# A change to a kernel

A Trainium2 kernel in Tile for eight cores. Each change is traced through the code before it is run; then its result is given, and at the end why.

## The inputs

From the reference program:

~~~python
kernel_name = 'mk_xattn_seq_d1_seqx_r4_edb9d5'
~~~

The reference program's inputs, by name, type and shape, before any split over the cores:

~~~text
x: bfloat16 [8, 256, 256]
ctx_1024: bfloat16 [8, 256, 256]
mask_BxSxS2_fk0: bfloat16 [8, 256, 256]
L0_xattn_Wq: bfloat16 [256, 256]
L0_xattn_bq: bfloat16 [256]
L0_xattn_Wk: bfloat16 [256, 256]
L0_xattn_bk: bfloat16 [256]
L0_xattn_Wv: bfloat16 [256, 256]
L0_xattn_bv: bfloat16 [256]
L0_xattn_Wo: bfloat16 [256, 256]
L0_xattn_bo: bfloat16 [256]
L0_xattn_Wg: bfloat16 [256, 256]
L0_xattn_bg: bfloat16 [256]
L0_xattn_W1: bfloat16 [1024, 256]
L0_xattn_b1: bfloat16 [1024]
L0_xattn_W2: bfloat16 [256, 1024]
L0_xattn_b2: bfloat16 [256]
L0_xattn_g1: bfloat16 [256]
L0_xattn_be1: bfloat16 [256]
L0_xattn_g2: bfloat16 [256]
L0_xattn_be2: bfloat16 [256]
~~~

## The kernel

This version passes the check below.

~~~python
from contextlib import ExitStack
import concourse.bass as bass
import concourse.tile as tile
from concourse import mybir
from concourse.masks import make_identity
from concourse.libnrt import CoreAddress, get_dma_mask_from_physical
from concourse.replica_groups import logical_to_physical_core_id
F32 = mybir.dt.float32
BF = mybir.dt.bfloat16
ACT = mybir.ActivationFunctionType
ALU = mybir.AluOpType
ENG = mybir.EngineType
PFX = "L0_xattn_"
GROUPS = [list(range(8))]
LOW, MIN_RC, MAX_RC = 1.0e-34, 1.0e-34, 1.0e33
SHIFT = -74.0
def mask_to_rank0(rank):
    return get_dma_mask_from_physical(logical_to_physical_core_id(rank, 0), logical_to_physical_core_id(0, 0))
def input_shard_spec():
    b = (("core_a", "core_b", "hbm"), None, None)
    return {"x": b, "ctx_1024": b, "mask_BxSxS2_fk0": b}
def kernel(tc, ins, outs):
    nc = tc.nc
    out = outs[0]
    W = {k: ins[PFX + k] for k in ("Wq", "bq", "Wk", "bk", "Wv", "bv", "Wo", "bo", "Wg", "bg", "W1", "b1", "W2", "b2", "g1", "be1", "g2", "be2")}
    with ExitStack() as st:
        cp = st.enter_context(tc.sbuf_pool(name="const", bufs=1))
        wk = st.enter_context(tc.sbuf_pool(name="work", bufs=2))
        pp = st.enter_context(tc.sbuf_pool(name="pexp", bufs=4))
        ps = st.enter_context(tc.psum_pool(name="ps", bufs=1))
        res = cp.tile([128, 2, 256], BF, name="res")
        with tc.manual_schedule(engines={ENG.Pool, ENG.PE, ENG.Activation, ENG.DVE}):
            last, good, redo = compute(nc, tc, ins, W, cp, wk, pp, ps, res)
        tc.hold_ready_signals(GROUPS, behind=last.ins)
        res2 = cp.tile([128, 2, 256], BF, name="res2")
        ok = nc.values_load(good[0:1, 0:1], min_val=0, max_val=1)
        with tc.If(ok < 1):
            redo(res2)
        fine = nc.values_load(good[0:1, 0:1], engines=(ENG.Pool, ENG.SP), min_val=0, max_val=1)
        with tc.If(fine < 1):
            nc.sync.dma_start(out=res[:], in_=res2[:])
        every = [cp.tile([128, 8, 256], BF, name=f"every{s}") for s in range(2)]
        n_inc = sum(bin(mask_to_rank0(r)).count("1") for r in range(1, 8))
        with tc.collective(replica_groups=GROUPS, shared_outs=[e[:] for e in every], sems=2) as cc:
            for s in range(2):
                for arm in tc.SwitchCoreId([ENG.Pool, ENG.SP], n=512):
                    rank = arm.logical % 8
                    if rank == 0:
                        if s == 0:
                            cc.wait_entry_barrier(synchronizes=[e[:] for e in every])
                        nc.sync.dma_start(out=out[0, s * 128:(s + 1) * 128, :], in_=res[:, s, :])
                        cc.wait_inc(cc.sems[s], n_inc, acquire=[every[s][:]])
                        nc.sync.dma_start(out=out[1:8, s * 128:(s + 1) * 128, :].rearrange("b p d -> p b d"), in_=every[s][:, 1:8, :])
                    else:
                        base = arm.logical - rank
                        tp = logical_to_physical_core_id(base, arm.node_id_4)
                        tgt = CoreAddress.from_physical(tp)
                        cc.remote_dma(every[s][:, rank, :], res[:, s, :], remote_sem=cc.sems[s], pid=tgt.pnc, routing_id=tgt.rid,
                                      dma_engine_mask=get_dma_mask_from_physical(arm.pa.phys, tp))
def compute(nc, tc, ins, W, cp, wk, pp, ps, res):
    V, A, P, T = nc.vector, nc.scalar, nc.gpsimd, nc.tensor
    mm = T.matmul
    x_sb = cp.tile([128, 2, 256], BF, name="x_sb")
    nc.sync.dma_start(out=x_sb[:, 0, :], in_=ins["x"][0, :128, :])
    A.dma_start(out=x_sb[:, 1, :], in_=ins["x"][0, 128:, :])
    m_sb = cp.tile([128, 2, 256], BF, name="m_sb")
    nc.sync.dma_start(out=m_sb[:], in_=ins["mask_BxSxS2_fk0"][0].rearrange("(s p) t -> p s t", p=128))
    A.preload_act_table_set("natural_log_exp_and_others")
    WT = {}
    for n, src, kk, oo in (("Wq", W["Wq"][:, :], 2, 256), ("Wk", W["Wk"][:, :], 2, 256), ("Wv", W["Wv"][:, :], 2, 256), ("Wo", W["Wo"][:, :], 2, 256),
                           ("ctx", ins["ctx_1024"][0], 2, 256), ("Wg", W["Wg"][:, :], 2, 256), ("W1", W["W1"][:, :], 2, 1024), ("W2", W["W2"][:, :], 8, 256)):
        WT[n] = cp.tile([128, kk, oo], BF, name=n + "T")
        nc.sync.dma_start_transpose(out=WT[n][:], in_=src)
    count = [0]
    def bank(i, shape, dt, name):
        count[0] += 1
        return ps.tile(shape, dt, name=f"{name}_{count[0]}", offset=2048 * i)
    z = cp.tile([128, 128], BF, name="z")
    V.memset(z[:], 0.0)
    def keep_busy(n, b=0, w=4):
        wps = bank(b, [128, w, 128], F32, "wps")
        for _ in range(n):
            mm(wps[:], lhsT=z[:], rhs=z[:, None, :].to_broadcast([128, w, 128]), start=True, stop=True)
    keep_busy(6)
    keep_busy(1, 0, 2)
    ident = cp.tile([128, 128], BF, name="ident")
    iot = cp.tile([128, 8], mybir.dt.int32, name="iot")
    P.iota(iot[:], pattern=[[-16, 8]], base=0, channel_multiplier=1)
    make_identity(nc, ident[:])
    par = [cp.tile([6 - 2 * g, 128], BF, name=f"par{g}") for g in range(2)]
    bt = cp.tile([128, 1792], BF, name="bt")
    V.memset(bt[:], 0.0)
    BO = {"bv": 0, "bo": 256, "b2": 512, "b1": 768}
    rows = {"g1": (0, 0), "be1": (0, 2), "bq": (0, 4), "g2": (1, 0), "be2": (1, 2)}
    def load_par(n):
        g, r = rows[n]
        P.dma_start(out=par[g][r:r + 2, :], in_=W[n][:].rearrange("(k p) -> k p", p=128))
    def load_bias(n):
        P.dma_start(out=bt[0:1, BO[n]:BO[n] + W[n].shape[0]], in_=W[n][:].rearrange("(o d) -> o d", o=1))
    va = cp.tile([128, 2, 16, 17], BF, name="va")
    for n in ("g1", "be1", "bq"):
        load_par(n)
    load_bias("bv")
    load_bias("bo")
    P.dma_start(out=bt[1:2, 256:512], in_=W["bg"][:].rearrange("(o d) -> o d", o=1))
    load_par("g2")
    load_par("be2")
    load_bias("b1")
    load_bias("b2")
    P.memset(va[:, :, :, 16:17], 1.0)
    low = cp.tile([128, 16, 17], BF, name="low")
    P.memset(low[:], 0.0)
    P.memset(low[0:1, :, 16:17], LOW)
    big = cp.tile([128, 128], BF, name="big")
    mneg = cp.tile([128, 2, 256], BF, name="mneg")
    P.tensor_scalar(big[:], ident[:], 4.0e9, None, op0=ALU.mult)
    P.tensor_scalar(mneg[:], m_sb[:], -1.0, None, op0=ALU.add)
    pm = cp.tile([128, 8], F32, name="pm")
    ge = cp.tile([128, 8], F32, name="ge")
    V.tensor_scalar(ge[:], iot[:], 0, None, op0=ALU.is_ge)
    V.tensor_scalar(pm[:], iot[:], 15, None, op0=ALU.is_le)
    V.tensor_tensor(pm[:], pm[:], ge[:], op=ALU.mult)
    c_neg1e9 = cp.tile([128, 1], F32, name="c_neg1e9")
    V.memset(c_neg1e9[:], -1.0e9)
    c_eps = cp.tile([128, 1], F32, name="c_eps")
    V.memset(c_eps[:], 1e-5)
    ones = cp.tile([128, 128], BF, name="ones")
    V.memset(ones[:], 1.0)
    pmx = [cp.tile([128, 4, 128], BF, name=f"pmx{i}") for i in range(2)]
    A.activation(pmx[1][:], pm[:, 4:8, None].to_broadcast([128, 4, 128]), ACT.Identity)
    V.tensor_copy(pmx[0][:], pm[:, 0:4, None].to_broadcast([128, 4, 128]))
    sel2 = cp.tile([128, 128], BF, name="sel2")
    def bias(ps, n):
        mm(ps, lhsT=sel2[:], rhs=bt[:, BO[n]:BO[n] + 256], start=True, stop=False)
    def biasT(ps, n, o, first):
        mm(ps, lhsT=bt[:, BO[n] + o:BO[n] + o + 128], rhs=sel2[:, :ps.shape[-1]], start=first, stop=False)
    mv = cp.tile([128, 2, 2], F32, name="mv1")
    st1 = cp.tile([128, 2, 6], F32, name="st1")
    rstd1 = cp.tile([128, 2, 1], F32, name="rstd1")
    def ln1_stats(s):
        V.bn_stats(st1[:, s, :], x_sb[:, s, :])
    def ln1_aggr(s):
        V.bn_aggr(mv[:, s, :], st1[:, s, :])
        A.activation(rstd1[:, s, :], mv[:, s, 1:2], ACT.Ln, bias=c_eps[:], scale=1.0)
        A.activation(rstd1[:, s, :], rstd1[:, s, :], ACT.Exp, scale=-0.5)
    ln1_stats(0)
    V.tensor_scalar(sel2[:], iot[:, 0:1].to_broadcast([128, 128]), 1, None, op0=ALU.is_le)
    ln1_aggr(0)
    ln1_stats(1)
    ln1_aggr(1)
    wT = cp.tile([128, 2, 256], BF, name="wT")
    mT_ps = bank(4, [128, 2, 256], BF, "mT_ps")
    for q in range(2):
        for t in range(2):
            T.transpose(mT_ps[:, t, q * 128:(q + 1) * 128], m_sb[:, q, t * 128:(t + 1) * 128], ident[:])
    w0 = cp.tile([128, 2], BF, name="w0")
    prm = [cp.tile([128, 6 - 2 * g], F32, name=f"prm{g}") for g in range(2)]
    pps = [None, None]
    def tr_prm(g):
        n = par[g].shape[0]
        pps[g] = bank(5 - g, [128, n], BF, "pps")
        T.transpose(pps[g][:], par[g][:], ident[:n, :n])
    def make_prm(g):
        V.tensor_copy(prm[g][:], pps[g][:])
    def col(n, i):
        g, r = rows[n]
        return prm[g][:, r + i:r + i + 1]
    keep_busy(1, 0, 2)
    xh = cp.tile([128, 2, 256], BF, name="xh")
    psT = [[bank(6 - 4 * s + k, [128, 128], BF, "psT") for k in range(2)] for s in range(2)]
    xnT = cp.tile([128, 2, 256], BF, name="xnT")
    qT = cp.tile([128, 2, 256], BF, name="qT")
    kT = cp.tile([128, 2, 256], BF, name="kT")
    qm = cp.tile([128, 2, 16, 128], BF, name="qm")
    def ln1(s):
        V.tensor_scalar(xh[:, s, :], x_sb[:, s, :], mv[:, s, 0:1], rstd1[:, s, :], op0=ALU.subtract, op1=ALU.mult)
        for k in range(2):
            T.transpose(psT[s][k][:], xh[:, s, k * 128:(k + 1) * 128], ident[:])
    def ln1_evac(s):
        A.activation(xnT[:, 0, s * 128:(s + 1) * 128], psT[s][0][:], ACT.Identity, bias=col("be1", 0), scale=col("g1", 0))
        V.tensor_scalar(xnT[:, 1, s * 128:(s + 1) * 128], psT[s][1][:], col("g1", 1), col("be1", 1), op0=ALU.mult, op1=ALU.add)
    def proj(o, n, m, ss=slice(0, 256)):
        for k in range(2):
            mm(o, lhsT=WT[n][:, k, m * 128:(m + 1) * 128], rhs=xnT[:, k, ss], start=(k == 0), stop=(k == 1))
    ln1(0)
    V.tensor_scalar(w0[:], mT_ps[:, :, 0], 1.0, 1.0e-6, op0=ALU.is_ge, op1=ALU.max)
    A.activation(wT[:], mT_ps[:], ACT.Exp, bias=c_neg1e9[:], scale=1.0e9)
    zs = bank(0, [128, 1], F32, "zs")
    xs = bank(1, [128, 2], F32, "xs")
    rz = cp.tile([128, 1], F32, name="rz")
    g1z = cp.tile([128, 2], F32, name="g1z")
    xm = cp.tile([128, 2], BF, name="xm")
    for t in range(2):
        mm(zs[:], lhsT=ones[:], rhs=w0[:, t:t + 1], start=(t == 0), stop=(t == 1))
    tr_prm(0)
    ln1(1)
    make_prm(0)
    for k in range(2):
        for t in range(2):
            mm(xs[:, k:k + 1], lhsT=xh[:, t, k * 128:(k + 1) * 128], rhs=w0[:, t:t + 1], start=(t == 0), stop=(t == 1))
    V.reciprocal(rz[:], zs[:])
    ln1_evac(0)
    V.tensor_scalar(g1z[:], prm[0][:, 0:2], rz[:], -1.0, op0=ALU.mult, op1=ALU.mult)
    ln1_evac(1)
    V.tensor_tensor(g1z[:], xs[:], g1z[:], op=ALU.mult)
    V.tensor_tensor(xm[:], g1z[:], prm[0][:, 2:4], op=ALU.subtract)
    q00 = bank(0, [128, 128], F32, "q")
    q01 = bank(6, [128, 128], F32, "q")
    q1 = bank(7, [128, 256], F32, "q")
    k0 = bank(1, [128, 256], F32, "k")
    k1 = bank(4, [128, 256], F32, "k")
    km = bank(5, [128, 2], F32, "km")
    proj(q00[:], "Wq", 0, slice(0, 128))
    for h in range(0, 4, 2):
        V.scalar_tensor_tensor(qm[:, 0, h:h + 2, :], q00[:, None, :].to_broadcast([128, 2, 128]), col("bq", 0),
                               pm[:, h:h + 2, None].to_broadcast([128, 2, 128]), op0=ALU.add, op1=ALU.mult)
    proj(k0[:], "Wk", 0)
    for m2 in range(2):
        for k in range(2):
            mm(km[:, m2:m2 + 1], lhsT=WT["Wk"][:, k, m2 * 128:(m2 + 1) * 128], rhs=xm[:, k:k + 1], start=(k == 0), stop=(k == 1))
    proj(q01[:], "Wq", 0, slice(128, 256))
    proj(q1[:], "Wq", 1)
    proj(k1[:], "Wk", 1)
    vps = bank(5, [128, 2, 256], F32, "v_")
    def make_v(t):
        bias(vps[:, t, :], "bv")
        for k in range(2):
            mm(vps[:, t, :], lhsT=xnT[:, k, t * 128:(t + 1) * 128], rhs=WT["Wv"][:, k, :], start=False, stop=(k == 1))
    def make_qm(s, h, n, eng=V):
        return eng.tensor_tensor(qm[:, s, h:h + n, :], qT[:, h // 8, None, s * 128:(s + 1) * 128].to_broadcast([128, n, 128]), pmx[h % 8 // 4][:, :n, :], op=ALU.mult)
    nkm = cp.tile([128, 2], F32, name="nkm")
    A.activation(nkm[:], km[:], ACT.Identity)
    A.activation(kT[:, 0, :], k0[:], ACT.Identity, bias=nkm[:, 0:1], scale=1.0)
    A.activation(qT[:, 0, 0:128], q00[:], ACT.Identity, bias=col("bq", 0), scale=1.0)
    A.activation(qT[:, 0, 128:256], q01[:], ACT.Identity, bias=col("bq", 0), scale=1.0)
    V.tensor_scalar(qT[:, 1, :], q1[:], col("bq", 1), None, op0=ALU.add)
    scs, pvs, pw = {}, {}, {}
    ON_PE = (7,)
    def scores(c):
        s, c4 = c // 4, c % 4
        m = c4 // 2
        scs[c] = bank(2 * (c % 2), [128, 2, 512], F32, "sc")
        for t in range(2):
            o = scs[c][:, t, :].rearrange("p (h s) -> p h s", h=4)
            tt = slice(t * 128, (t + 1) * 128)
            if c == 0:
                continue
            mm(o, lhsT=kT[:, m, tt], rhs=qm[:, s, 4 * c4:4 * c4 + 4, :], start=True, stop=(c not in ON_PE))
            if c in ON_PE:
                mm(o, lhsT=mneg[:, s, tt], rhs=big[:, None, :].to_broadcast([128, 4, 128]), start=False, stop=True)
        if c == 0:
            for h in range(0, 4, 2):
                for t in range(2):
                    o = scs[c][:, t, :].rearrange("p (h s) -> p h s", h=4)
                    mm(o[:, h:h + 2, :], lhsT=kT[:, 0, t * 128:(t + 1) * 128], rhs=qm[:, 0, h:h + 2, :], start=True, stop=True)
    def expo(c):
        pw[c] = pp.tile([128, 2, 4, 128], BF, name="p")
        A.activation(pw[c][:].rearrange("p t h s -> p t (h s)"), scs[c][:], ACT.Exp, bias=SHIFT, scale=0.25)
    def mul(c):
        s = c // 4
        if c in ON_PE:
            return
        w = pp.tile([128, 2, 4, 128], BF, name="pw")
        V.tensor_tensor(w[:], pw[c][:], wT[:, :, None, s * 128:(s + 1) * 128].to_broadcast([128, 2, 4, 128]), op=ALU.mult)
        pw[c] = w
    def pv0(s):
        pvs[s] = bank(6 + s, [128, 16, 17], F32, "pv")
        mm(pvs[s][:], lhsT=sel2[:], rhs=low[:], start=True, stop=False)
    def pvm(c):
        s, c4 = c // 4, c % 4
        for j in range(4):
            h = 4 * c4 + j
            for t in range(2):
                mm(pvs[s][:, h, :], lhsT=pw[c][:, t, j, :], rhs=va[:, t, h, :], start=False, stop=(c4 == 3 and j == 3 and t == 1))
    X = [{}, {}]
    def pre(s, half):
        ss = slice(s * 128, (s + 1) * 128)
        if half == 0:
            X[s]["pr"] = bank(4 + s, [128, 256], F32, "pr")
            bias(X[s]["pr"][:], "bo")
            mm(X[s]["pr"][:], lhsT=ident[:], rhs=x_sb[:, s, :], start=False, stop=False)
        else:
            for k in range(2):
                mm(X[s]["pr"][:], lhsT=WT["ctx"][:, k, ss], rhs=WT["Wg"][:, k, :], start=False, stop=False)
    def norm(s):
        o = X[s]["o"] = wk.tile([128, 16, 16], BF, name="o")
        rc = wk.tile([128, 16, 1], F32, name="rc")
        V.reciprocal(rc[:], pvs[s][:, :, 16:17])
        X[s]["rc"] = rc
        V.tensor_tensor(o[:], pvs[s][:, :, 0:16], rc[:].to_broadcast([128, 16, 16]), op=ALU.mult)
    def oT(s):
        oT_ps = X[s]["oT_ps"] = bank(6, [128, 2, 128], BF, "oT_ps")
        of = X[s]["o"][:].rearrange("p h d -> p (h d)")
        for k in range(2):
            T.transpose(oT_ps[:, k, :], of[:, k * 128:(k + 1) * 128], ident[:])
    def oT_evac(s):
        t = X[s]["oT"] = wk.tile([128, 2, 128], BF, name="oT")
        V.tensor_copy(t[:], X[s]["oT_ps"][:])
    def wo(s):
        for k in range(2):
            mm(X[s]["pr"][:], lhsT=X[s]["oT"][:, k, :], rhs=WT["Wo"][:, k, :], start=False, stop=(k == 1))
    def stats(s):
        st6 = wk.tile([128, 6], F32, name="st6")
        V.bn_stats(st6[:], X[s]["pr"][:])
        X[s]["mv"] = wk.tile([128, 2], F32, name="mv2")
        V.bn_aggr(X[s]["mv"][:], st6[:])
    def rstd(s):
        r = X[s]["rstd"] = wk.tile([128, 1], F32, name="rstd")
        A.activation(r[:], X[s]["mv"][:, 1:2], ACT.Ln, bias=c_eps[:], scale=1.0)
        A.activation(r[:], r[:], ACT.Exp, scale=-0.5)
    def t2(s):
        t = X[s]["t2"] = wk.tile([128, 256], F32, name="t2")
        A.activation(t[:], X[s]["pr"][:], ACT.Identity)
    def t2h(s):
        t = X[s]["t2h"] = wk.tile([128, 256], BF, name="t2h")
        V.tensor_scalar(t[:], X[s]["pr"][:], X[s]["mv"][:, 0:1], X[s]["rstd"][:], op0=ALU.subtract, op1=ALU.mult)
    def lT(s):
        X[s]["lT_ps"] = [bank(2 + k, [128, 128], BF, "lT")[:] for k in range(2)]
        for k in range(2):
            T.transpose(X[s]["lT_ps"][k], X[s]["t2h"][:, k * 128:(k + 1) * 128], ident[:])
    def lT_evac(s):
        l = X[s]["lT"] = [wk.tile([128, 128], BF, name=f"lTs{k}") for k in range(2)]
        A.activation(l[0][:], X[s]["lT_ps"][0], ACT.Identity, bias=col("be2", 0), scale=col("g2", 0))
        V.tensor_scalar(l[1][:], X[s]["lT_ps"][1], col("g2", 1), col("be2", 1), op0=ALU.mult, op1=ALU.add)
    def ffn1_bias(s, which=(0, 1)):
        n = X[s]["n"] = 2 if s == 0 else 4
        per = 8 // n
        h = X[s].setdefault("hp", {})
        hT = X[s].setdefault("hT", {})
        for i in which:
            b = (0, 1)[i] if s == 0 else (4, 6, 0, 1)[i]
            h[i] = bank(b, [128, per, 128], F32, "hp")[:]
            hT[i] = wk.tile([128, per, 128], BF, name=f"hT{s}_{i}")
            for j in range(per):
                biasT(h[i][:, j, :], "b1", (i * per + j) * 128, j == 0)
    def ffn1(s, i):
        n = X[s]["n"]
        for j in range(8 // n):
            f = i * 8 // n + j
            for k in range(2):
                mm(X[s]["hp"][i][:, j, :], lhsT=WT["W1"][:, k, f * 128:(f + 1) * 128], rhs=X[s]["lT"][k][:], start=False, stop=(j == 8 // n - 1 and k == 1))
    def relu(s, i, on_act):
        if on_act:
            A.activation(X[s]["hT"][i][:], X[s]["hp"][i], ACT.Relu)
        else:
            V.tensor_scalar(X[s]["hT"][i][:], X[s]["hp"][i], 0.0, None, op0=ALU.max)
    def ffn2_bias(s):
        X[s]["yo"] = bank(7 - 5 * s, [128, 256], F32, "yo")
        bias(X[s]["yo"][:], "b2")
    def ffn2(s, i, last):
        n = X[s]["n"]
        for j in range(8 // n):
            f = i * 8 // n + j
            mm(X[s]["yo"][:], lhsT=X[s]["hT"][i][:, j, :], rhs=WT["W2"][:, f, :], start=False, stop=(j == 8 // n - 1 and last))
    def final(s, res=res):
        V.tensor_tensor(res[:, s, :], X[s]["yo"][:], X[s]["t2"][:], op=ALU.add)
    off = cp.tile([128, 2, 16], BF, name="off")
    good = cp.tile([1, 1], mybir.dt.int32, name="good")
    def check(s):
        r = X[s]["rc"][:].rearrange("p h o -> p (h o)")
        c = wk.tile([128, 16], F32, name="clamped")
        P.tensor_scalar(c[:], r, MIN_RC, MAX_RC, op0=ALU.max, op1=ALU.min)
        P.tensor_tensor(off[:, s, :], c[:], r, op=ALU.subtract)
    def verdict():
        n = bank(7, [1, 32], F32, "n")
        mm(n[:], lhsT=ones[:, 0:1], rhs=off[:].rearrange("p s h -> p (s h)"), start=True, stop=True)
        tot = wk.tile([1, 1], F32, name="tot")
        V.tensor_reduce(tot[:], n[:], axis=mybir.AxisListType.X, op=ALU.add)
        V.tensor_scalar(good[:], tot[:], 0.0, None, op0=ALU.is_equal)
    def redo(res2):
        bk = wk.tile([2, 128], BF, name="bk")
        nc.sync.dma_start(out=bk[:], in_=W["bk"][:].rearrange("(k p) -> k p", p=128))
        bps = bank(0, [128, 2], BF, "bps")
        T.transpose(bps[:], bk[:], ident[:2, :2])
        bkc = wk.tile([128, 2], F32, name="bkc")
        V.tensor_copy(bkc[:], bps[:])
        kf = wk.tile([128, 2, 256], BF, name="kf")
        for m in range(2):
            k_ = bank(1 + m, [128, 256], F32, "kf")
            for k in range(2):
                mm(k_[:], lhsT=WT["Wk"][:, k, m * 128:(m + 1) * 128], rhs=xnT[:, k, :], start=(k == 0), stop=(k == 1))
            V.tensor_scalar(kf[:, m, :], k_[:], bkc[:, m:m + 1], None, op0=ALU.add)
        for s in range(2):
            pvs[s] = bank(7, [128, 16, 17], F32, "pv")
            for c in range(4):
                sc = bank(2 * (c % 2), [128, 4, 256], F32, "scx")
                for j in range(4):
                    h = 4 * c + j
                    mm(sc[:, j, :], lhsT=qm[:, s, h, :], rhs=kf[:, h // 8, :], start=(j % 2 == 0), stop=False)
                for j in range(4):
                    mm(sc[:, j, :], lhsT=big[:], rhs=mneg[:, s, :], start=False, stop=(j % 2 == 1))
                nmax = wk.tile([128, 4], F32, name="nmax")
                V.tensor_reduce(nmax[:], sc[:], axis=mybir.AxisListType.X, op=ALU.max)
                V.tensor_scalar(nmax[:], nmax[:], -0.25, None, op0=ALU.mult)
                p = wk.tile([128, 4, 256], BF, name="pf")
                pT_ps = bank(4 + c % 2, [128, 2, 4, 128], BF, "pT")
                for j in range(4):
                    A.activation(p[:, j, :], sc[:, j, :], ACT.Exp, bias=nmax[:, j:j + 1], scale=0.25)
                    for t in range(2):
                        T.transpose(pT_ps[:, t, j, :], p[:, j, t * 128:(t + 1) * 128], ident[:])
                pw[0] = wk.tile([128, 2, 4, 128], BF, name="pTs")
                V.tensor_copy(pw[0][:], pT_ps[:])
                for j in range(4):
                    h = 4 * c + j
                    for t in range(2):
                        mm(pvs[s][:, h, :], lhsT=pw[0][:, t, j, :], rhs=va[:, t, h, :], start=(h == 0 and t == 0), stop=(h == 15 and t == 1))
            rest(s, res2)
    def rest(s, res2):
        X[s] = {}
        norm(s)
        pre(s, 0)
        pre(s, 1)
        oT(s)
        oT_evac(s)
        wo(s)
        stats(s)
        rstd(s)
        t2(s)
        t2h(s)
        lT(s)
        lT_evac(s)
        n = 2 if s == 0 else 4
        ffn1_bias(s, range(n))
        for i in range(n):
            ffn1(s, i)
            relu(s, i, True)
        ffn2_bias(s)
        for i in range(n):
            ffn2(s, i, i == n - 1)
        final(s, res2)
    scores(0)
    expo(0)
    make_qm(0, 4, 4)
    for h in range(0, 16, 4):
        last = make_qm(1, h, 4, P)
    V.tensor_scalar(kT[:, 1, :], k1[:], nkm[:, 1:2], None, op0=ALU.add)
    scores(1)
    expo(1)
    make_v(0)
    tr_prm(1)
    make_v(1)
    make_qm(0, 8, 4)
    make_qm(0, 12, 4)
    make_prm(1)
    V.tensor_copy(va[:, :, :, 0:16], vps[:].rearrange("p t (h d) -> p t h d", d=16))
    scores(2)
    expo(2)
    mul(0)
    pre(0, 0)
    pv0(0)
    scores(3)
    expo(3)
    pvm(0)
    pre(0, 1)
    mul(1)
    scores(4)
    expo(4)
    pvm(1)
    pre(1, 0)
    mul(2)
    scores(5)
    expo(5)
    pvm(2)
    mul(3)
    pvm(3)
    norm(0)
    check(0)
    scores(6)
    expo(6)
    pv0(1)
    mul(4)
    scores(7)
    expo(7)
    pvm(4)
    mul(5)
    oT(0)
    mul(6)
    oT_evac(0)
    pvm(5)
    pvm(6)
    wo(0)
    pvm(7)
    norm(1)
    check(1)
    stats(0)
    pre(1, 1)
    ffn1_bias(0)
    rstd(0)
    t2(0)
    t2h(0)
    oT(1)
    oT_evac(1)
    lT(0)
    wo(1)
    lT_evac(0)
    stats(1)
    verdict()
    ffn1_bias(1, (0, 1))
    ffn1(0, 0)
    ffn1(0, 1)
    rstd(1)
    t2h(1)
    relu(0, 0, True)
    relu(0, 1, True)
    ffn2_bias(0)
    ffn1_bias(1, (2,))
    lT(1)
    lT_evac(1)
    t2(1)
    ffn2(0, 0, False)
    ffn2(0, 1, True)
    ffn1_bias(1, (3,))
    final(0)
    for i in range(4):
        ffn1(1, i)
        relu(1, i, i % 2 == 1)
        if i == 0:
            ffn2_bias(1)
    for i in range(4):
        ffn2(1, i, i == 3)
    final(1)
    return last, good, redo
~~~

## The check

Each version is built for the chip and then run in the instruction-level simulator with its race detector on. The run must end, and the outputs must be finite and agree with the reference within bounds. A version can fail by a data race, a semaphore race, a deadlock, NaN or inf, wrong values, a read of memory that it has not written, or a refusal by the build. The simulator fills memory that was never written with NaN and refuses most reads of bytes that still belong to an earlier tile. Tile gives a tile its slot at its first write; tiles of one tag take their slots in the order in which the code first writes them, while other ready work may be reordered; a deadlock over slots is found when the kernel is built. The race detector takes semaphore waits and drains, with what follows from them, as order. Queue order serves between TensorE's matmuls and transposes, except in the row-tile case below; on another engine it does not order a compute instruction's write after an earlier compute instruction's read, whatever the distance. It also counts as data races, when nothing orders them, two engines on one PSUM bank and 32-partition quadrant, reads included; two matmuls from different row tiles of one tiling mode into one bank and quadrant; and two Pool instructions in which different Q7 cores both read or both write the same 16 partitions, the cores being counted from each operand's start partition. A wait on an engine's compute instruction covers its earlier compute instructions. Most reads of SBUF or PSUM bytes last written under another tensor's name are refused, padding included.

## Change 1, to the kernel above

~~~diff
--- before.py
+++ after.py
@@ -83,10 +83,6 @@
             mm(wps[:], lhsT=z[:], rhs=z[:, None, :].to_broadcast([128, w, 128]), start=True, stop=True)
     keep_busy(6)
     keep_busy(1, 0, 2)
-    ident = cp.tile([128, 128], BF, name="ident")
-    iot = cp.tile([128, 8], mybir.dt.int32, name="iot")
-    P.iota(iot[:], pattern=[[-16, 8]], base=0, channel_multiplier=1)
-    make_identity(nc, ident[:])
     par = [cp.tile([6 - 2 * g, 128], BF, name=f"par{g}") for g in range(2)]
     bt = cp.tile([128, 1792], BF, name="bt")
     V.memset(bt[:], 0.0)
@@ -97,24 +93,31 @@
         P.dma_start(out=par[g][r:r + 2, :], in_=W[n][:].rearrange("(k p) -> k p", p=128))
     def load_bias(n):
         P.dma_start(out=bt[0:1, BO[n]:BO[n] + W[n].shape[0]], in_=W[n][:].rearrange("(o d) -> o d", o=1))
-    va = cp.tile([128, 2, 16, 17], BF, name="va")
     for n in ("g1", "be1", "bq"):
         load_par(n)
-    load_bias("bv")
-    load_bias("bo")
-    P.dma_start(out=bt[1:2, 256:512], in_=W["bg"][:].rearrange("(o d) -> o d", o=1))
-    load_par("g2")
-    load_par("be2")
-    load_bias("b1")
-    load_bias("b2")
-    P.memset(va[:, :, :, 16:17], 1.0)
+    ident = cp.tile([128, 128], BF, name="ident")
+    iot = cp.tile([128, 8], mybir.dt.int32, name="iot")
+    P.iota(iot[:], pattern=[[-16, 8]], base=0, channel_multiplier=1)
+    make_identity(nc, ident[:])
+    va = cp.tile([128, 2, 16, 17], BF, name="va")
     low = cp.tile([128, 16, 17], BF, name="low")
-    P.memset(low[:], 0.0)
-    P.memset(low[0:1, :, 16:17], LOW)
     big = cp.tile([128, 128], BF, name="big")
-    mneg = cp.tile([128, 2, 256], BF, name="mneg")
-    P.tensor_scalar(big[:], ident[:], 4.0e9, None, op0=ALU.mult)
-    P.tensor_scalar(mneg[:], m_sb[:], -1.0, None, op0=ALU.add)
+    pmx = [cp.tile([128, 4, 128], BF, name=f"pmx{i}") for i in range(2)]
+    def pool_loads(names):
+        for n in names:
+            if n == "bg":
+                P.dma_start(out=bt[1:2, 256:512], in_=W["bg"][:].rearrange("(o d) -> o d", o=1))
+            elif n in rows:
+                load_par(n)
+            else:
+                load_bias(n)
+    def pool_constants():
+        P.memset(va[:, :, :, 16:17], 1.0)
+        P.memset(low[:], 0.0)
+        P.memset(low[0:1, :, 16:17], LOW)
+        P.tensor_copy(pmx[0][:], pm[:, 0:4, None].to_broadcast([128, 4, 128]))
+        P.tensor_scalar(big[:], ident[:], 4.0e9, None, op0=ALU.mult)
+    pool_loads(("bv",))
     pm = cp.tile([128, 8], F32, name="pm")
     ge = cp.tile([128, 8], F32, name="ge")
     V.tensor_scalar(ge[:], iot[:], 0, None, op0=ALU.is_ge)
@@ -124,11 +127,11 @@
     V.memset(c_neg1e9[:], -1.0e9)
     c_eps = cp.tile([128, 1], F32, name="c_eps")
     V.memset(c_eps[:], 1e-5)
+    c_mhalf = cp.tile([128, 1], F32, name="c_mhalf")
+    V.memset(c_mhalf[:], -0.5)
     ones = cp.tile([128, 128], BF, name="ones")
     V.memset(ones[:], 1.0)
-    pmx = [cp.tile([128, 4, 128], BF, name=f"pmx{i}") for i in range(2)]
     A.activation(pmx[1][:], pm[:, 4:8, None].to_broadcast([128, 4, 128]), ACT.Identity)
-    V.tensor_copy(pmx[0][:], pm[:, 0:4, None].to_broadcast([128, 4, 128]))
     sel2 = cp.tile([128, 128], BF, name="sel2")
     def bias(ps, n):
         mm(ps, lhsT=sel2[:], rhs=bt[:, BO[n]:BO[n] + 256], start=True, stop=False)
@@ -143,11 +146,15 @@
         V.bn_aggr(mv[:, s, :], st1[:, s, :])
         A.activation(rstd1[:, s, :], mv[:, s, 1:2], ACT.Ln, bias=c_eps[:], scale=1.0)
         A.activation(rstd1[:, s, :], rstd1[:, s, :], ACT.Exp, scale=-0.5)
+    mneg = cp.tile([128, 2, 256], BF, name="mneg")
     ln1_stats(0)
     V.tensor_scalar(sel2[:], iot[:, 0:1].to_broadcast([128, 128]), 1, None, op0=ALU.is_le)
     ln1_aggr(0)
     ln1_stats(1)
     ln1_aggr(1)
+    V.tensor_scalar(mneg[:], m_sb[:], -1.0, None, op0=ALU.add)
+    pool_loads(("bo", "bg", "g2", "be2", "b1", "b2"))
+    pool_constants()
     wT = cp.tile([128, 2, 256], BF, name="wT")
     mT_ps = bank(4, [128, 2, 256], BF, "mT_ps")
     for q in range(2):
@@ -165,6 +172,7 @@
     def col(n, i):
         g, r = rows[n]
         return prm[g][:, r + i:r + i + 1]
+    tr_prm(0)
     keep_busy(1, 0, 2)
     xh = cp.tile([128, 2, 256], BF, name="xh")
     psT = [[bank(6 - 4 * s + k, [128, 128], BF, "psT") for k in range(2)] for s in range(2)]
@@ -183,25 +191,25 @@
         for k in range(2):
             mm(o, lhsT=WT[n][:, k, m * 128:(m + 1) * 128], rhs=xnT[:, k, ss], start=(k == 0), stop=(k == 1))
     ln1(0)
-    V.tensor_scalar(w0[:], mT_ps[:, :, 0], 1.0, 1.0e-6, op0=ALU.is_ge, op1=ALU.max)
-    A.activation(wT[:], mT_ps[:], ACT.Exp, bias=c_neg1e9[:], scale=1.0e9)
+    A.activation(wT[:, :, 0:128], mT_ps[:, :, 0:128], ACT.Exp, bias=c_neg1e9[:], scale=1.0e9)
+    make_prm(0)
     zs = bank(0, [128, 1], F32, "zs")
     xs = bank(1, [128, 2], F32, "xs")
     rz = cp.tile([128, 1], F32, name="rz")
     g1z = cp.tile([128, 2], F32, name="g1z")
     xm = cp.tile([128, 2], BF, name="xm")
+    ln1(1)
+    V.tensor_scalar(w0[:], wT[:, :, 0], 1.0e-6, None, op0=ALU.max)
     for t in range(2):
         mm(zs[:], lhsT=ones[:], rhs=w0[:, t:t + 1], start=(t == 0), stop=(t == 1))
-    tr_prm(0)
-    ln1(1)
-    make_prm(0)
     for k in range(2):
         for t in range(2):
             mm(xs[:, k:k + 1], lhsT=xh[:, t, k * 128:(k + 1) * 128], rhs=w0[:, t:t + 1], start=(t == 0), stop=(t == 1))
+    ln1_evac(0)
     V.reciprocal(rz[:], zs[:])
-    ln1_evac(0)
+    ln1_evac(1)
+    A.activation(wT[:, :, 128:256], mT_ps[:, :, 128:256], ACT.Exp, bias=c_neg1e9[:], scale=1.0e9)
     V.tensor_scalar(g1z[:], prm[0][:, 0:2], rz[:], -1.0, op0=ALU.mult, op1=ALU.mult)
-    ln1_evac(1)
     V.tensor_tensor(g1z[:], xs[:], g1z[:], op=ALU.mult)
     V.tensor_tensor(xm[:], g1z[:], prm[0][:, 2:4], op=ALU.subtract)
     q00 = bank(0, [128, 128], F32, "q")
@@ -249,13 +257,14 @@
             if c in ON_PE:
                 mm(o, lhsT=mneg[:, s, tt], rhs=big[:, None, :].to_broadcast([128, 4, 128]), start=False, stop=True)
         if c == 0:
-            for h in range(0, 4, 2):
-                for t in range(2):
+            for t in range(2):
+                for h in range(0, 4, 2):
                     o = scs[c][:, t, :].rearrange("p (h s) -> p h s", h=4)
                     mm(o[:, h:h + 2, :], lhsT=kT[:, 0, t * 128:(t + 1) * 128], rhs=qm[:, 0, h:h + 2, :], start=True, stop=True)
     def expo(c):
         pw[c] = pp.tile([128, 2, 4, 128], BF, name="p")
-        A.activation(pw[c][:].rearrange("p t h s -> p t (h s)"), scs[c][:], ACT.Exp, bias=SHIFT, scale=0.25)
+        for ts in ((0, 2),) if c in range(1, 7) else ((0, 1), (1, 2)):
+            A.activation(pw[c][:, ts[0]:ts[1]].rearrange("p t h s -> p t (h s)"), scs[c][:, ts[0]:ts[1], :], ACT.Exp, bias=SHIFT, scale=0.25)
     def mul(c):
         s = c // 4
         if c in ON_PE:
@@ -306,14 +315,20 @@
         V.bn_aggr(X[s]["mv"][:], st6[:])
     def rstd(s):
         r = X[s]["rstd"] = wk.tile([128, 1], F32, name="rstd")
-        A.activation(r[:], X[s]["mv"][:, 1:2], ACT.Ln, bias=c_eps[:], scale=1.0)
-        A.activation(r[:], r[:], ACT.Exp, scale=-0.5)
+        if s == 0:
+            P.tensor_tensor(r[:], X[s]["mv"][:, 1:2], c_eps[:], op=ALU.add)
+            P.tensor_tensor(r[:], r[:], c_mhalf[:], op=ALU.pow)
+        else:
+            A.activation(r[:], X[s]["mv"][:, 1:2], ACT.Ln, bias=c_eps[:], scale=1.0)
+            A.activation(r[:], r[:], ACT.Exp, scale=-0.5)
     def t2(s):
         t = X[s]["t2"] = wk.tile([128, 256], F32, name="t2")
         A.activation(t[:], X[s]["pr"][:], ACT.Identity)
     def t2h(s):
         t = X[s]["t2h"] = wk.tile([128, 256], BF, name="t2h")
-        V.tensor_scalar(t[:], X[s]["pr"][:], X[s]["mv"][:, 0:1], X[s]["rstd"][:], op0=ALU.subtract, op1=ALU.mult)
+        for k in range(2):
+            kc = slice(k * 128, (k + 1) * 128)
+            V.tensor_scalar(t[:, kc], X[s]["pr"][:, kc], X[s]["mv"][:, 0:1], X[s]["rstd"][:], op0=ALU.subtract, op1=ALU.mult)
     def lT(s):
         X[s]["lT_ps"] = [bank(2 + k, [128, 128], BF, "lT")[:] for k in range(2)]
         for k in range(2):
@@ -450,13 +465,13 @@
     pv0(0)
     scores(3)
     expo(3)
+    pre(0, 1)
     pvm(0)
-    pre(0, 1)
     mul(1)
     scores(4)
     expo(4)
+    pre(1, 0)
     pvm(1)
-    pre(1, 0)
     mul(2)
     scores(5)
     expo(5)
@@ -471,45 +486,45 @@
     mul(4)
     scores(7)
     expo(7)
+    oT(0)
     pvm(4)
     mul(5)
-    oT(0)
+    oT_evac(0)
     mul(6)
-    oT_evac(0)
+    wo(0)
     pvm(5)
+    stats(0)
+    rstd(0)
     pvm(6)
-    wo(0)
     pvm(7)
+    t2h(0)
     norm(1)
     check(1)
-    stats(0)
+    t2(0)
     pre(1, 1)
     ffn1_bias(0)
-    rstd(0)
-    t2(0)
-    t2h(0)
+    keep_busy(1, 3)
+    lT(0)
     oT(1)
     oT_evac(1)
-    lT(0)
+    lT_evac(0)
     wo(1)
-    lT_evac(0)
     stats(1)
+    rstd(1)
     verdict()
-    ffn1_bias(1, (0, 1))
     ffn1(0, 0)
     ffn1(0, 1)
-    rstd(1)
-    t2h(1)
+    ffn1_bias(1, (0, 1))
     relu(0, 0, True)
     relu(0, 1, True)
+    t2h(1)
     ffn2_bias(0)
-    ffn1_bias(1, (2,))
+    ffn2(0, 0, False)
+    ffn2(0, 1, True)
     lT(1)
     lT_evac(1)
     t2(1)
-    ffn2(0, 0, False)
-    ffn2(0, 1, True)
-    ffn1_bias(1, (3,))
+    ffn1_bias(1, (2, 3))
     final(0)
     for i in range(4):
         ffn1(1, i)
~~~

### Trace

**Step 1. The hunks in order.**
1. `ident`, `iot`, `P.iota` and `make_identity` leave their place before `par`.
2. They return after the `g1`, `be1`, `bq` loads. The other Pool work goes into `pool_loads` and `pool_constants`. `pmx` moves up, and `pmx[0]` is written by Pool.
3. `c_mhalf`, a [128,1] F32 tile, is new. `pmx[0]` leaves the DVE.
4. `mneg` moves to the DVE, after `ln1_aggr(1)`. The remaining loads and constants follow it.
5. `tr_prm(0)` (bank 5) goes before `keep_busy` (bank 0).
6. `wT` is written in two halves. `w0` derives from `wT` instead of `mT_ps` (bank 4). `make_prm(0)`, `ln1(1)`, `zs` and the evacuations are reordered.
7. `scores(0)` swaps its loops. `expo` is split for c = 0 and 7.
8. `rstd(0)` moves to Pool as add then pow. `t2h` is split by column halves.
9. `pre(0,1)` and `pre(1,0)` go before their `pvm` calls.
10. The tail is reordered, and `keep_busy(1, 3)` on bank 3 is new.

**Step 2. Names and first writers.** Is `pm` defined when `pool_constants` reads it? The function is defined earlier, but it is called after `V.tensor_tensor(pm[:], pm[:], ge[:], op=ALU.mult)`, so both the name and the bytes exist. `pool_loads` covers bo, bg, g2, be2, b1, b2, and bv comes earlier, so every row of the old list is still loaded. `V.memset(bt[:], 0.0)` precedes all of the `bt` loads. `par[0]` receives rows 0:2, 2:4 and 4:6 before `T.transpose(pps[g][:], par[g][:], ident[:n, :n])` with n = 6. `par[1]` receives its four rows before `tr_prm(1)`. `c_mhalf` is filled by `V.memset(c_mhalf[:], -0.5)`.

**Step 3. Pool against DVE early on.** Could the two queues wait on each other? Pool runs three loads, iota, identity, the bv load, six loads, the memsets, the `pmx[0]` copy, `big`, then `make_qm(1, ...)`. The DVE's `ge` waits for iota, and Pool's copy waits for `pm`, which depends on nothing later on Pool. The DVE's first read of `pmx[0]` is `make_qm(0, 8, 4)`, since h = 4 picks `pmx[1]`. Pool's `make_qm(1, h)` needs `qT`, which ACT and DVE write before anything of theirs that waits on it. All arrows point forward. `low` is written twice from start partition 0, so partition 0 belongs to the same core both times.

**Step 4. The mask weights.** Does `w0` keep its value? A mask of 1 gives exp(1e9 − 1e9) = 1, and the Trainium skill describes the affine as one fused multiply-add with a single rounding, so the argument is exactly 0. A mask of 0 gives 0, raised to 1e-6 by `max`. For a 0/1 mask this matches the old is_ge form. Column 0 lies in `wT[:, :, 0:128]`, which is written earlier in program order. The second half, 128:256, is first read by `mul(4)`, where s = 1, long after its write. Bank 4 is read twice by ACT, and `k1` takes the bank afterwards.

**Step 5. Early PSUM banks.** Does some engine reach a new tile before it has performed the old tile's last read? PE runs mT (bank 4), pps (5), wps (0), psT (6, 7), psT (2, 3), zs (0), xs (1), then q00 (0), k0 (1), km (5), q01 (6), q1 (7), k1 (4). The DVE runs xh(0), make_prm, xh(1), w0, evac(0), reciprocal, evac(1), g1z, xm. zs needs w0, which needs ACT's first half of `wT`, which needs only mT. q00 needs the reciprocal, and k0 needs the g1z product. km needs make_prm, which is much earlier. No cycle appears.

**Step 6. scores(0) and the split expo.** For t = 0, h = 0 and h = 2 write columns 0:256 and 256:512 of bank 0; t = 1 does the same in bank 1. The second `start=True` clears the first's bits, but neither half accumulates further, so the data stays. ACT may now read bank 0 while PE writes bank 1. The Trainium skill places collisions per bank and quadrant, so these do not meet. For c = 7, t = 0 completes its mneg matmul before t = 1 starts. The slices [128,1,512] match on both sides, and c = 1..6 still use one instruction.

**Step 7. pexp slots.** The tag "p" has eight tiles in four slots. p[4] waits for mul(0), and p[7] waits for mul(3); both precede it. w[4] waits for pvm(0), and w[6] for pvm(2). The moves of `pre` put no bank 6 or 7 work out of order: pr(0) is bank 4, freed by `make_prm(1)`, and pr(1) is bank 5, freed by the `va` copy.

**Step 8. The tail, queue by queue.** PE: oT(0), pvm(4), wo(0), pvm(5), pvm(6), pvm(7), pre(1,1), ffn1_bias(0), wps, lT(0), oT(1), wo(1), n, ffn1(0). DVE: mul(4), mul(5), oT_evac(0), mul(6), stats(0), t2h(0), norm(1), oT_evac(1), lT_evac(0), stats(1), tot. Pool: check(0), rstd(0), check(1). ACT: expo(7), t2(0), lT_evac(0), rstd(1), relu.
wo(0) waits for oT_evac(0), which needs oT(0). stats(0) waits for wo(0). pvm(6) needs mul(6), placed before stats(0). t2h(0) waits for Pool's rstd(0), which waits only for stats(0). norm(1) waits for pvm(7), and no PE item before pvm(7) waits on t2h(0). check(1) follows norm(1), and the verdict matmul follows check(1). The chain has no loop.

**Step 9. Late banks.** Is bank 3 free for `keep_busy(1, 3)`? scs[7] holds banks 2 and 3, and expo(7)'s two reads end its use. pvm(7), ahead of it on PE, already needs them. lT k = 1 then takes bank 3 after the dummy on the same engine. oT(0) takes bank 6 after norm(0), and oT(1) after oT_evac(0). ffn1_bias(1) takes bank 4 after t2(0) and t2h(0), and bank 6 after oT_evac(1). Parts 2 and 3 take banks 0 and 1 after both relu(0) reads, which ffn2(0) has already waited for. yo(0) takes bank 7 after the verdict's reduce. yo(1) takes bank 2 after lT_evac(1). pr(0) is complete: bias, x and ctx come before wo(0), which carries the stop.

**Step 10. Pool's rstd.** Operands `mv`, `c_eps`, `c_mhalf` and `r` are all F32 [128,1] in SBUF, so the ban on Pool in PSUM is respected. (var + 1e-5)^-0.5 equals exp(-0.5 ln(...)). The second instruction reads and writes `r` on the same partitions from the same start, so core k meets only its own data, and Tile tracks the dependency. Whether Pool accepts `ALU.pow` in a two-tensor form, the Trainium skill does not say; that remains open. `redo` also calls `rstd(0)`, now with Pool work in the `If`; `ok` is loaded with no engine restriction printed, unlike `fine`.

**Step 11. t2h halves and shared reads.** The two DVE writes cover 0:128 and 128:256 before the transposes read the same slices. ACT's `t2(0)` and the DVE's `t2h(0)` read bank 4. That would be a collision if unordered, but Tile serializes any same-bank pair of two engines within a tensor, and `t2(0)` comes later in the code.

**Step 12. Weighing.** No race, cycle, stale read or value change was found. The riskiest new access is `P.tensor_tensor(r[:], r[:], c_mhalf[:], op=ALU.pow)`; `V.memset(c_mhalf[:], -0.5)` and the `stats(0)` before it close its data, leaving only the opcode's legality as a doubt. The forecast is a pass, with a build refusal the next most likely result.

Verdict before the run: it passes the check (chance of passing: 86 in 100).

### Result

The version passed the check.

## Why change 1 passed

A near version deadlocked:

~~~text
concourse.bass_interp.DeadlockException: Deadlock detected!
Tile wps_37_488 (needed by I-489, InstMatmult from kernel.py::83) is waiting for a slot of tag 'offset=6144 bytes=2048 bufs=1 align_bytes=32' of pool 'ps' (bufs=1); all of that tag's slots are held by lT_36_485.
If the tiles on a line above must be live at the same time, raise bufs= for their tag or give some of them another tag.
If tiles on the same bytes must be live at the same time, give one of them other bytes, for example with offset= or a larger ring window.
Core 0, ins I-491, InstMatmult from kernel.py::303 deadlocked waiting for instruction I-489, InstMatmult from kernel.py::83 to start in instruction I-491
[cut]
~~~

From that version to this one:

~~~diff
--- before.py
+++ after.py
@@ -153,4 +153,5 @@
     ln1_stats(1)
     ln1_aggr(1)
+    V.tensor_scalar(mneg[:], m_sb[:], -1.0, None, op0=ALU.add)
     pool_loads(("bo", "bg", "g2", "be2", "b1", "b2"))
     pool_constants()
@@ -503,6 +504,6 @@
     pre(1, 1)
     ffn1_bias(0)
+    keep_busy(1, 3)
     lT(0)
-    keep_busy(1, 3)
     oT(1)
     oT_evac(1)
~~~

The place most easily broken is bank 3 in the tail. Three tiles use it in turn before `lT(1)`: `scs[7]` (banks 2 and 3), the `keep_busy(1, 3)` dummy, and the k = 1 tile of `lT(0)`. Here the dummy stands before `lT(0)`. Its slot opens after expo(7)'s reads, which `pvm(7)`, earlier on PE, already needs. No other engine reads the dummy, so for bank 3 `lT(0)` waits only for PE's own earlier work.

In the near version the dummy followed `lT(0)`. That version also lacks the write of `mneg`, a separate fault that the message does not report and that has no part in the loop below. The message says `wps_37_488` waits for the slot at offset 6144, which is 3 × 2048, held by `lT_36_485`. That slot frees once the DVE half of `lT_evac(0)` has read it. On the DVE this stands behind `oT_evac(1)`, which needs `oT(1)`, and `oT(1)` is behind the dummy on PE. The message has I-491 waiting for I-489 to start; its source line, 303, counted from the hunk headers, is the transpose in `oT`, so I-491 is one of `oT(1)`'s transposes.

The deciding rule, a tag's slot passing on only when its holder is released, comes from the message (`bufs=1`); the queue order comes from the code under `tc.manual_schedule`. The near version's deadlock yields no program, so nothing reaches a chip.

The trace in hindsight. Step 9 decided it: the dummy takes bank 3 after expo(7), and "lT k = 1 then takes bank 3 after the dummy on the same engine". Step 8's queue lists, recounted, match the code and hold no loop, though the PE-to-DVE loop one line away was not drawn.

Step 5 is false in "which needs only mT": the first-half activation also reads `bias=c_neg1e9[:]`, filled by the DVE much earlier, so its conclusion stands.

Step 10 left open whether Pool takes `ALU.pow` with two tensors; the pass settles that for the build and simulator, not for the chip. Whether the `redo` arm's Pool `rstd(0)` was executed is not shown.

To carry over. When a dummy matmul is placed in a single-slot PSUM bank, check whether the bank's current tile is freed by an engine whose queue first needs matmuls standing behind the dummy on PE.
